# A change to a kernel

A Trainium2 kernel in raw Bass. Each change is traced through the code before it is run; then its result is given, and at the end why.

## The inputs

From the reference program:

~~~python
kernel_name = 'mk_rec_standalone_d1_rec_r8_1f0f46'
_drawn_inputs = setup_inputs
def setup_inputs(seed: int=0):
    np.random.seed(seed)
    _w = jnp.asarray
    def _rec_inputs():
        import jax
        import jax.numpy as jnp
        _rk = jax.random.key(seed)
        r_hist_items = -0.000161372 + 0.999968 * jax.random.normal(jax.random.fold_in(_rk, 1), (512, 200, 128), jnp.float32)
        r_hist_mask = jax.random.bernoulli(jax.random.fold_in(_rk, 2), 0.5013, (512, 200))
        r_hist_age_hours = jax.random.uniform(jax.random.fold_in(_rk, 3), (512, 200), jnp.float32, 0.0, 168)
        r_hist_popularity = jax.random.uniform(jax.random.fold_in(_rk, 4), (512, 200), jnp.float32, 0.0, 0.999999)
        return (r_hist_items, r_hist_mask, r_hist_age_hours, r_hist_popularity)
    r_hist_items, r_hist_mask, r_hist_age_hours, r_hist_popularity = _rec_inputs()
    def _L0_rec_setup():
        import jax, jax.numpy as jnp
        import numpy as np
        B, T, D = (512, 200, 128)
        K_SHORT = 5
        key = jax.random.key(seed)
        ks = jax.random.split(key, 8)
        hist_items = jax.random.normal(ks[0], (B, T, D), dtype=jnp.float32)
        hist_mask = jax.random.randint(ks[1], (B, T), 0, 2).astype(bool)
        hist_mask = hist_mask.at[:, 0].set(True)
        hist_age_hours = jax.random.uniform(ks[2], (B, T), dtype=jnp.float32) * 168.0
        hist_popularity = jax.random.uniform(ks[3], (B, T), dtype=jnp.float32)
        s = 1.0 / float(np.sqrt(D))
        Wq = jax.random.normal(ks[4], (D, D), dtype=jnp.float32) * s
        Wk = jax.random.normal(ks[5], (D, D), dtype=jnp.float32) * s
        Wv = jax.random.normal(ks[6], (D, D), dtype=jnp.float32) * s
        gate_w = jax.random.normal(ks[7], (1, 2), dtype=jnp.float32) * 0.5
        gate_b = jnp.zeros((1,), dtype=jnp.float32)
        ln_gamma = jnp.ones((D,), dtype=jnp.float32)
        ln_beta = jnp.zeros((D,), dtype=jnp.float32)
        decay_alpha = jnp.asarray(0.05, dtype=jnp.float32)
        return {'hist_items': hist_items, 'hist_mask': hist_mask, 'hist_age_hours': hist_age_hours, 'hist_popularity': hist_popularity, 'Wq': Wq, 'Wk': Wk, 'Wv': Wv, 'gate_w': gate_w, 'gate_b': gate_b, 'ln_gamma': ln_gamma, 'ln_beta': ln_beta, 'decay_alpha': decay_alpha}
    _L0_rec_all = _L0_rec_setup()
    _L0_rec_in = {k: v for k, v in _L0_rec_all.items() if k in ('Wq', 'Wk', 'Wv', 'gate_w', 'gate_b', 'ln_gamma', 'ln_beta', 'decay_alpha')}
    del _L0_rec_all
    return {'r_hist_items': r_hist_items, 'r_hist_mask': r_hist_mask, 'r_hist_age_hours': r_hist_age_hours, 'r_hist_popularity': r_hist_popularity, 'L0_rec_Wq': _L0_rec_in['Wq'], 'L0_rec_Wk': _L0_rec_in['Wk'], 'L0_rec_Wv': _L0_rec_in['Wv'], 'L0_rec_gate_w': _L0_rec_in['gate_w'], 'L0_rec_gate_b': _L0_rec_in['gate_b'], 'L0_rec_ln_gamma': _L0_rec_in['ln_gamma'], 'L0_rec_ln_beta': _L0_rec_in['ln_beta'], 'L0_rec_decay_alpha': _L0_rec_in['decay_alpha']}
def setup_inputs(seed=0):
    import zlib
    import numpy as np
    out = dict(_drawn_inputs(seed))
    spreads = {'L0_rec_ln_gamma': (1.0, 0.2), 'L0_rec_ln_beta': (0.0, 0.1)}
    factors = {'r_hist_popularity': 64.0, 'L0_rec_gate_w': 8.0}
    for name, (base, spread) in spreads.items():
        noise = np.random.default_rng([zlib.crc32(name.encode()), seed]).standard_normal(out[name].shape)
        drawn = base * np.exp(spread * noise) if base else spread * noise
        out[name] = jnp.asarray(drawn.astype(out[name].dtype))
    for name, factor in factors.items():
        out[name] = (out[name] * factor).astype(out[name].dtype)
    return out
~~~

## The kernel

This version passes the check below. Parts that the changes do not touch are left out, as marked.

~~~python
import concourse.bass as bass
from concourse import mybir
from concourse.alu_op_type import AluOpType as ALU
from contextlib import ExitStack
F32 = mybir.dt.float32
U8 = mybir.dt.uint8
I32 = mybir.dt.int32
U32 = mybir.dt.uint32
ACT = mybir.ActivationFunctionType
AX = mybir.AxisListType
NUSER, NITEM, D = 512, 200, 128
P = 128
LAST = 5
PU = 8
ROWS = NITEM // PU
TU = P // PU
NTILE = NUSER // TU
PAIR = 2
NPAIR = NTILE // PAIR
GP = 4
NGROUP = NPAIR // GP
SLOTS = 10
PROWS = PAIR * ROWS
CG = 4
PUSERS = PAIR * TU
SLOTS_OF_GROUP = GP * PAIR
MEAN_AT = 2 * D
WX_BEHIND = 6
LAST_PAIR = NPAIR - 1
KEPT_AT, FIRST_KEPT = 6, 4
BIG, FLOOR, TINY = 3.0e38, -1.0e38, 1e-12
Q32 = 32
SCALE = float(D) ** -0.5
DOTS = 18
GPROD = ROWS - DOTS
GCHUNKS = ((0, 4), (4, GPROD))
POOL_IOTA = 6
POOL_CONSTANTS = 15
BLOCKS = P // Q32
GATE_STEP = 3
ST_AT = 2 * Q32
DVE_BANKS = 3
GROUP_ROWS = GP * PROWS
POOL_OWN = 3
def build(nc, items, mask, age, pop, Wq, Wk, Wv, gate_w, gate_b, gamma, beta, decay_alpha, out):
    items_t = items.rearrange("u t d -> (u t d)").rearrange("(g p n) -> g p n", p=P, n=ROWS * D)
    items_rows = items.rearrange("u t d -> (u t) d")
    mask_t, age_t = (a.rearrange("u t -> (u t)").rearrange("(g j n) -> j g n", j=BLOCKS, n=Q32 * ROWS) for a in (mask, age))
    mask_n = mask.rearrange("(q u) t -> u q t", u=P)
    age_rows, pop_rows = (a.rearrange("u (t o) -> (u t) o", o=1) for a in (age, pop))
    ctx = ExitStack()
    with ctx:
        def sb(name, shape, dt=F32):
            return ctx.enter_context(nc.sbuf_tensor(name, shape, dt))
        def bank(name):
            return ctx.enter_context(nc.psum_tensor(name, [P, 512], F32))
        def sem(name):
            return ctx.enter_context(nc.semaphore(name))
# ... lines 59 to 66 left out
        gam, bet = sb("gam", [P, D]), sb("bet", [P, D])
        gw, gb, da = sb("gw", [P, 2]), sb("gb", [P, 1]), sb("da", [P, 1])
# ... lines 69 to 74 left out
        pop_taken, age_taken = sb("pop_taken", [P, NGROUP, LAST]), sb("age_taken", [P, NGROUP, LAST])
# ... lines 76 to 82 left out
        first_row = sb("first_row", [P, NGROUP], U32)
# ... lines 84 to 86 left out
        lw = sb("lw", [P, NGROUP, LAST])
        short = sb("short", [P, D])
        mblk = sb("mblk", [P, 2, PAIR, ROWS, TU])
# ... lines 90 to 114 left out
        ps_group = bank("ps_group")
        ps_fin = bank("ps_fin")
        hide_v, at = ps_dve[:, 0:GROUP_ROWS], GROUP_ROWS
        short_v, user_v = ps_dve[:, at:at + D], ps_dve[:, at + D:at + 2 * D]
        own_v, rden_v = ps_dve[:, at + 2 * D:at + 2 * D + TU], ps_dve[:, at + 2 * D + TU:at + 2 * D + TU + 1]
        st_v = ps_fin[:, ST_AT:ST_AT + 13 * NGROUP].rearrange("p (n q) -> p n q", q=NGROUP)
        valid_v = ps_fin[:, 2 * ST_AT:2 * ST_AT + NGROUP * LAST].rearrange("p (q l) -> p q l", l=LAST)
        c_query = tuple(b[:, 0:D] for b in ps_query)
        x_loaded = [sem(f"x_loaded{i}") for i in range(SLOTS)]
        ld_weights, ld_wv, ld_alpha = sem("ld_weights"), sem("ld_wv"), sem("ld_alpha")
        ld_mask_s, ld_age_s, ld_mask_u, ld_small = sem("ld_mask_s"), sem("ld_age_s"), sem("ld_mask_u"), sem("ld_small")
        last_gathered = sem("last_gathered")
        pool_setup, dve_setup, act_setup = sem("pool_setup"), sem("dve_setup"), sem("act_setup")
        wqk_done, wqk_ready = sem("wqk_done"), sem("wqk_ready")
        wv_turned, wv_ready = sem("wv_turned"), sem("wv_ready")
        sp_exp_in, sp_exp, sp_ln_in, sp_ln, alpha_ready, decay_exp = (
            sem("sp_exp_in"), sem("sp_exp"), sem("sp_ln_in"), sem("sp_ln"), sem("alpha_ready"), sem("decay_exp"))
        decay_ln, tiny_ready = sem("decay_ln"), sem("tiny_ready")
        gate_in, gate_exp, rows_ready = sem("gate_in"), sem("gate_exp"), sem("rows_ready")
        short_part = sem("short_part")
        row_copied, gathered = sem("row_copied"), sem("gathered")
        mask_ready = sem("mask_ready")
        mblk_ready = sem("mblk_ready")
        sum_done, sum_copied = sem("sum_done"), sem("sum_copied")
        cnt_ready, cnt_spread, rcnt_rows_ready = sem("cnt_ready"), sem("cnt_spread"), sem("rcnt_rows_ready")
        mean_done, mean_copied = sem("mean_done"), sem("mean_copied")
        query_done, query_ready = sem("query_done"), sem("query_ready")
        gprod_ready = sem("gprod_ready")
# ... lines 143 to 147 left out
        wsum_ready, den_done, rden_ready, scale_ready = (
            sem("wsum_ready"), sem("den_done"), sem("rden_ready"), sem("scale_ready"))
# ... lines 150 to 155 left out
        def steps(step, last_step, first=0):
            for s in range(first, last_step + 1):
                step(s // GP, s % GP)
        def slots(slot, first=0):
            for n in range(first, NTILE + WX_BEHIND + 3):
                slot(n)
        def tile(n):
            return 0 <= n < NTILE
        def query_slot(n):
            return n if n < WX_BEHIND else n + 1
        def at(s, t):
            return (s * PAIR + t) % SLOTS
        def has(s, back, n=NPAIR):
            return 0 <= s - back < n
        def sum_bank(s, t):
            return ps_acc[2 * (s * PAIR + t) % 3]
        def wx_bank(s, t):
            return ps_acc[(2 * (s * PAIR + t + WX_BEHIND) + 1) % 3]
        def mean_cols(s, t):
            return sum_bank(s, t)[:, MEAN_AT:MEAN_AT + TU]
        def rows(i, a, b):
            return x[:, i, a * D:b * D].rearrange("p (r d) -> p r d", d=D)
        @block.sync
        def _(sp):
            def store(q):
                sp.wait_ge(y_ready, q + 1)
                sp.dma_start(out[bass.ds(q * P, P), :], y[:, bass.ds(q, 1), :].rearrange("p q d -> p (q d)")
                             ).then_inc(y_stored, 16)
            def load(n):
                i = n % SLOTS
                if n >= SLOTS:
                    sp.wait_ge(wx_done, n - SLOTS + 1)
                sp.dma_start(x[:, i, :], items_t[n, :, :]).then_inc(x_loaded[i], 16)
            for j in range(BLOCKS // 2):
                sp.dma_start(mask_s[j * Q32:(j + 1) * Q32, :], mask_t[j, :, :]).then_inc(ld_mask_s, 16)
            load(0)
            for dst, src in ((wq, Wq), (wk, Wk)):
                sp.dma_start(dst[:, :], src).then_inc(ld_weights, 16)
            sp.dma_start(mask_u[:, :, :], mask_n).then_inc(ld_mask_u, 16)
            load(1)
            for j in range(BLOCKS):
                sp.dma_start(decay_s[j * Q32:(j + 1) * Q32, :], age_t[j, :, :]).then_inc(ld_age_s, 16)
            load(2)
            sp.dma_start(wv[:, :], Wv).then_inc(ld_wv, 16)
            load(3)
            sp.dma_start(gw[:, :], gate_w.broadcast_to([P, 2])).then_inc(ld_small, 16)
            for dst, src in ((gb, gate_b), (gam, gamma), (bet, beta)):
                sp.dma_start(dst[:, :], src.unsqueeze(0).broadcast_to([P, src.shape[0]])).then_inc(ld_small, 16)
            for n in range(4, NTILE):
                load(n)
            for q in range(NGROUP):
                store(q)
            sp.wait_ge(y_stored, 16 * NGROUP)
        @block.gpsimd
        def _(pool):
            made = [0]
            def link(ins):
                made[0] += 1
                ins.then_inc(pool_setup, 1)
                pool.wait_ge(pool_setup, made[0])
            def select(ap, op, pattern, base, mult, fill):
                link(nc.gpsimd.affine_select(out=ap, in_=ap, compare_op=op, fill=fill, base=base,
                                             pattern=pattern, channel_multiplier=mult))
            def build_mblk(n):
                s, t = divmod(n, PAIR)
                if n >= 2 * PAIR:
                    pool.wait_ge(sum_done, n - 2 * PAIR + 1)
                nc.gpsimd.tensor_tensor(mblk[:, s % 2, t, :, :], own[:, :].unsqueeze(1).broadcast_to([P, ROWS, TU]),
                                        mask_f[:, n, :].unsqueeze(2).broadcast_to([P, ROWS, TU]), ALU.mult
                                        ).then_inc(mblk_ready, 1)
            def build_pblk(n):
                s, t = divmod(n, PAIR)
                pool.wait_ge(exp_done, n + 1)
                if n >= 2 * PAIR:
                    pool.wait_ge(wx_done, n - 2 * PAIR + 1)
                nc.gpsimd.tensor_tensor(pblk[:, s % 2, t, :, :], own[:, :].unsqueeze(1).broadcast_to([P, ROWS, TU]),
                                        ex[:, t, :].unsqueeze(2).broadcast_to([P, ROWS, TU]), ALU.mult
                                        ).then_inc(pblk_ready, 1)
            def products(n):
                s, t = divmod(n, PAIR)
                pool.wait_ge(query_ready, s * PAIR + t + 1)
                if has(s, 1):
                    pool.wait_ge(gsums_done, (s - 1) * PAIR + t + 1)
                r0 = DOTS
                for a, b in GCHUNKS:
                    nc.gpsimd.tensor_tensor(gprod[:, t, a * D:b * D].rearrange("p (r d) -> p r d", d=D),
                                            rows(at(s, t), r0 + a, r0 + b),
                                            query[:, s % 2, t, :].unsqueeze(1).broadcast_to([P, b - a, D]),
                                            ALU.mult).then_inc(gprod_ready, 1)
            def inverse_deviation(q):
                pool.wait_ge(var_ready, q + 1)
                nc.gpsimd.tensor_tensor(rstd[:, :], vare[:, :], half[:, :], ALU.pow).then_inc(rstd_ready, 1)
# ... lines 248 to 266 left out
            def gather(g):
                if has(g, 1):
                    pool.wait_ge(short_part, g * LAST)
                nc.gpsimd.tensor_copy(group_row[:, :], first_row[:, bass.ds(g, 1)]).then_inc(row_copied, 1)
                pool.wait_ge(row_copied, g + 1)
                pool.sem_inc(pool_passed, 1)
                nc.gpsimd.indirect_dma_start(
                    out=taken[:, :, :].rearrange("p i d -> p (i d)"), out_offset=None, in_=items_rows,
                    in_offset=bass.IndirectOffsetOnAxis(ap=group_row[:, :], axis=0)).then_inc(gathered, 16)
            def slot(n):
                g, i = divmod(n, SLOTS_OF_GROUP)
                if tile(n - WX_BEHIND + 1):
                    build_pblk(n - WX_BEHIND + 1)
                if i == 0 and has(g, 2, NGROUP):
                    inverse_deviation(g - 2)
                if tile(n + 2):
                    build_mblk(n + 2)
                if tile(n) and query_slot(n) == n:
                    products(n)
                if tile(n - 1) and query_slot(n - 1) == n:
                    products(n - 1)
                if i == 4 and g < NGROUP:
                    gather(g)
                if n in (1, 3, 5):
                    gather_context((n + 1) // 2)
            def gather_context(q):
                for dst, src in ((pop_taken, pop_rows), (age_taken, age_rows)):
                    nc.gpsimd.indirect_dma_start(
                        out=dst[:, q, :], out_offset=None, in_=src,
                        in_offset=bass.IndirectOffsetOnAxis(ap=first_row[:, q:q + 1], axis=0)).then_inc(last_gathered, 16)
            pool.wait_ge(rows_ready, 1)
            gather_context(0)
            slots(slot)
            assert made[0] == POOL_CONSTANTS
        @block.tensor
        def _(pe):
            def sum_rows(dst, blk, s, t, col):
                for m in range(ROWS):
                    c = 32 * ((m + col) % CG)
                    ins = nc.tensor.matmul(dst[c:c + TU, 0:D], blk[:, s % 2, t, m, :], x[:, at(s, t), m * D:(m + 1) * D],
                                           start=(m < CG), stop=(m >= ROWS - CG))
                return ins
            def make_mean(s, t):
                pe.wait_ge(sum_copied, s * PAIR + t + 1)
                nc.tensor.matmul(mean_cols(s, t), sums[:, t, :], fold[:, :], start=True, stop=True).then_inc(mean_done, 1)
            def make_query(s, t):
                pe.wait_ge(mean_copied, s * PAIR + t + 1)
                if not has(s, 1):
                    pe.wait_ge(wqk_ready, 1)
                if has(s, 1):
                    pe.wait_ge(dots_done, (s - 1) * PAIR + t + 1)
                nc.tensor.matmul(c_query[t], mean_p[:, t, :, :].rearrange("p u c -> p (u c)"), wqk[:, :],
                                 start=True, stop=True).then_inc(query_done, 1)
            def fold_pair(s):
                g, c = s // GP, PUSERS * (s % GP)
                if s % GP == 0:
                    if has(g, 1):
                        pe.wait_ge(att_t_ready, g)
                    else:
                        pe.wait_ge(wv_ready, 1)
                for t in range(PAIR):
                    pe.wait_ge(wx_copied, s * PAIR + t + 1)
                    ins = nc.tensor.matmul(ps_group[:, c + t * TU:c + (t + 1) * TU], wx[:, s % 2, t, :], fold[:, :],
                                           start=True, stop=True)
                ins.then_inc(wx_folded, 1)
            def masked_sums(n):
                s, t = divmod(n, PAIR)
                pe.wait_ge(x_loaded[n % SLOTS], 16 * (n // SLOTS + 1))
                pe.wait_ge(mblk_ready, n + 1)
                if n > WX_BEHIND + 1:
                    pe.wait_ge(wx_copied, n - WX_BEHIND - 1)
                sum_rows(sum_bank(s, t), mblk, s, t, 0).then_inc(sum_done, 1)
            def weighted_sums(n):
                s, t = divmod(n, PAIR)
                pe.wait_ge(pblk_ready, n + 1)
                if n > 2:
                    pe.wait_ge(wx_copied, n - 2)
                if tile(n + WX_BEHIND - 1):
                    pe.wait_ge(mean_copied, n + WX_BEHIND)
                sum_rows(wx_bank(s, t), pblk, s, t, 1).then_inc(wx_done, 1)
            def sum_weights(g):
                pe.wait_ge(wsum_ready, g)
                nc.tensor.matmul(ps_fin[:, 0:1], wsum_blk[:, :, :].rearrange("p t u -> p (t u)"), ones[:, :],
                                 start=True, stop=True).then_inc(den_done, 1)
            def make_long(g):
                pe.wait_ge(att_t_ready, g)
                nc.tensor.matmul(ps_fin[:, 256:384], att_t[:, :], wv_t[:, :], start=True, stop=True).then_inc(long_done, 1)
            def slot(n):
                g, i = divmod(n, SLOTS_OF_GROUP)
                w = n - WX_BEHIND
                if tile(n):
                    masked_sums(n)
                if n == 0:
                    pe.wait_ge(ld_weights, 32)
                    nc.tensor.matmul(ps_group[:, 0:D], wq[:, :], wk[:, :], start=True, stop=True).then_inc(wqk_done, 1)
                if i == 5 and g == NGROUP:
                    sum_weights(g)
                if tile(w):
                    weighted_sums(w)
                if tile(n - 1) and query_slot(n - 1) == n:
                    make_query(*divmod(n - 1, PAIR))
                if tile(n):
                    make_mean(*divmod(n, PAIR))
                if tile(n) and query_slot(n) == n:
                    make_query(*divmod(n, PAIR))
                if tile(w - 1) and w % PAIR == 0:
                    fold_pair(w // PAIR - 1)
                if i == 4 and 0 < g < NGROUP:
                    sum_weights(g)
                if i == 7 and 0 < g:
                    make_long(g)
                if n == 2 * PAIR - 1:
                    pe.wait_ge(ld_wv, 16)
                    nc.tensor.transpose(ps_group[:, 0:D], wv[:, :], ident[:, :]).then_inc(wv_turned, 1)
            pe.wait_ge(pool_setup, POOL_CONSTANTS)
            pe.wait_ge(cnt_ready, 1)
            nc.tensor.matmul(ps_fin[:, 0:NTILE], own_rows[:, :, :].rearrange("p c u -> p (c u)"), cnt_p[:, :],
                             start=True, stop=True).then_inc(cnt_spread, 1)
            pe.wait_ge(dve_setup, DVE_BANKS)
            slots(slot)
        @block.scalar
        def _(act):
            def sum_products(n, a, b):
                s, t = divmod(n, PAIR)
                if a == 0 and has(s, 2):
                    act.wait_ge(kept_ready, s - 1)
                act.wait_ge(gprod_ready, (s * PAIR + t) * len(GCHUNKS) + (1 if b <= GCHUNKS[0][1] else 2))
                for r in range(a, b):
                    src = gprod[:, t, r * D:(r + 1) * D]
                    ins = nc.scalar.activation(src, src, ACT.Copy,
                                               accum_out=score[:, s % 2, t, DOTS + r:DOTS + r + 1])
                if b == GPROD:
                    ins.then_inc(gsums_done, 1)
            def copy_sums(n):
                s, t = divmod(n, PAIR)
                act.wait_ge(sum_done, s * PAIR + t + 1)
                if has(s, 1):
                    act.wait_ge(mean_done, (s - 1) * PAIR + t + 1)
                nc.scalar.activation(sums[:, t, :], sum_bank(s, t)[:, 0:D], ACT.Copy,
                                     scale=rcnt_rows[:, bass.ds(s * PAIR + t, 1)]).then_inc(sum_copied, 1)
            def copy_weighted(n):
                s, t = divmod(n, PAIR)
                if has(s, 2):
                    act.wait_ge(wx_folded, s - 1)
                act.wait_ge(wx_done, s * PAIR + t + 1)
                nc.scalar.activation(wx[:, s % 2, t, :], wx_bank(s, t)[:, 0:D], ACT.Copy).then_inc(wx_copied, 1)
            def copy_mean(n):
                s, t = divmod(n, PAIR)
                act.wait_ge(mean_done, s * PAIR + t + 1)
                nc.scalar.activation(mean_p[:, t, :, :], mean_cols(s, t).unsqueeze(2).broadcast_to([P, TU, PU]), ACT.Copy
                                     ).then_inc(mean_copied, 1)
            def copy_query(n):
                s, t = divmod(n, PAIR)
                act.wait_ge(query_done, s * PAIR + t + 1)
                if has(s, 2):
                    act.wait_ge(gprod_ready, ((s - 2) * PAIR + t + 1) * len(GCHUNKS))
                nc.scalar.activation(query[:, s % 2, t, :], c_query[t], ACT.Copy).then_inc(query_ready, 1)
            def exponential(n):
                s, t = divmod(n, PAIR)
                act.wait_ge(nmax_ready, s + 1 + (t if s == LAST_PAIR else 0))
                if has(s, 1):
                    act.wait_ge(pblk_ready, (s - 1) * PAIR + t + 1)
                if s % GP == 0 and has(s, 1) and t == 0:
                    act.wait_ge(wsum_ready, s // GP)
                i = (s % GP) * PAIR + t
                nc.scalar.activation(ex[:, t, :], kept[:, t, 0:ROWS], ACT.Exp, bias=nmax_p[:, t:t + 1],
                                     accum_out=wsum[:, i:i + 1]).then_inc(exp_done, 1)
            def log_decay():
                act.wait_ge(alpha_ready, 1)
                act.wait_ge(ld_age_s, 16 * BLOCKS)
                nc.scalar.activation(decay_s[:, :], decay_s[:, :], ACT.Exp, scale=soft[:, 5:6]).then_inc(decay_exp, 1)
                act.wait_ge(decay_exp, 1)
                act.wait_ge(tiny_ready, 1)
                nc.scalar.activation(decay_s[:, :], decay_s[:, :], ACT.Ln, bias=tiny[:, :]).then_inc(decay_ln, 1)
            def exp_gate():
                act.wait_ge(gate_in, 1)
                nc.scalar.activation(st_v[:, 10:12, :], st_v[:, 8:10, :], ACT.Exp).then_inc(gate_exp, 1)
            def lead_slot(n):
                copy_sums(n)
                if tile(n - 1):
                    sum_products(n - 1, 0, 2)
                copy_mean(n)
                if tile(n - 1):
                    sum_products(n - 1, 2, GCHUNKS[0][1])
                copy_query(n)
                if tile(n - 1):
                    sum_products(n - 1, GCHUNKS[0][1], GPROD)
                if n == 0:
                    log_decay()
            def slot(n):
                w = n - WX_BEHIND
                if n < WX_BEHIND:
                    lead_slot(n)
                else:
                    if tile(n - 1) and query_slot(n - 1) == n:
                        copy_mean(n - 1)
                    if tile(n - 2) and query_slot(n - 2) == n - 1:
                        sum_products(n - 2, 0, 2)
                    elif n == WX_BEHIND + 1:
                        sum_products(n - 2, 0, 2)
                    if tile(n):
                        copy_sums(n)
                    if n > WX_BEHIND and tile(n - 2):
                        sum_products(n - 2, 2, GPROD)
                    if tile(n - 1) and query_slot(n - 1) == n:
                        copy_query(n - 1)
                    if n == PAIR * GATE_STEP + 1:
                        exp_gate()
                if n % PAIR == 0 and n >= 2 * PAIR and n < NTILE + 1:
                    exponential(n - 2 * PAIR)
                    exponential(n - 2 * PAIR + 1)
                if n == NTILE + 1:
                    exponential(NTILE - 2)
                if n == NTILE + 3:
                    exponential(NTILE - 1)
                if tile(w):
                    copy_weighted(w)
            for j in range(BLOCKS // 2, BLOCKS):
                act.dma_start(mask_s[j * Q32:(j + 1) * Q32, :], mask_t[j, :, :]).then_inc(ld_mask_s, 16)
            act.dma_start(da[:, :], decay_alpha.unsqueeze(0).broadcast_to([P, 1])).then_inc(ld_alpha, 16)
            nc.scalar.preload_act_table_set("natural_log_exp_and_others")
            act.wait_ge(sp_exp_in, 1)
# ... lines 489 to 494 left out
        def _(dve):
            made = [0]
            def link(ins):
                made[0] += 1
                ins.then_inc(dve_setup, 1)
                dve.wait_ge(dve_setup, made[0])
            V = nc.vector
            CNT, LOW, FIRST, DEN, RDEN, SPOP, T0, Z, ZNEG, ZABS, EZNEG, EZABS, GATE = (st_v[:, n, :] for n in range(13))
            RDEN_S, SAGE, T1, Z_S, GDIV = (st[:, n, :] for n in range(5))
            def setup_mask():
                dve.wait_ge(ld_mask_s, 16 * BLOCKS)
                link(V.tensor_copy(hide_s[:, :], mask_s[:, :]))
                V.transpose(mask_f[:, :, :].rearrange("p g r -> p r g"),
                            hide_s[:, :].rearrange("p (q r) -> p r q", r=ROWS)).then_inc(mask_ready, 1)
            def setup_counts():
                dve.wait_ge(mask_ready, 1)
                V.tensor_reduce(cnt_p[:, :], mask_f[:, :, :], AX.X, ALU.add).then_inc(cnt_ready, 1)
            def setup_hidden():
                link(V.tensor_scalar(hide_s[:, :], hide_s[:, :], -1.0, BIG, ALU.add, ALU.mult))
            def setup_inverse_counts():
                dve.wait_ge(cnt_spread, 1)
                link(V.tensor_scalar(cnt_rows[:, :], ps_fin[:, 0:NTILE], 1e-6, None, ALU.add))
                V.reciprocal(rcnt_rows[:, :], cnt_rows[:, :]).then_inc(rcnt_rows_ready, 1)
            def setup_first_rows():
                dve.wait_ge(ld_mask_u, 16)
                link(V.tensor_reduce(CNT, mask_u[:, :, :], AX.X, ALU.add))
                link(V.tensor_scalar(CNT, CNT, 1.0, None, ALU.max))
                link(V.tensor_scalar(LOW, CNT, -float(LAST), None, ALU.add))
                link(V.tensor_scalar(FIRST, LOW, 0.0, None, ALU.max))
                dve.wait_ge(pool_setup, POOL_IOTA)
                V.tensor_tensor(first_row[:, :], FIRST, user0[:, :], ALU.add).then_inc(rows_ready, 1)
            def setup_wqk():
                dve.wait_ge(wqk_done, 1)
                V.tensor_scalar(wqk[:, :], ps_group[:, 0:D], SCALE, None, ALU.mult).then_inc(wqk_ready, 1)
            def setup_wv():
                dve.wait_ge(wv_turned, 1)
                V.tensor_copy(wv_t[:, :], ps_group[:, 0:D]).then_inc(wv_ready, 1)
            def setup_alpha():
                dve.wait_ge(ld_alpha, 16)
                V.scalar_tensor_tensor(out=soft[:, 0:1], in0=da[:, :], scalar=-1.0, in1=da[:, :],
                                       op0=ALU.mult, op1=ALU.min).then_inc(sp_exp_in, 1)
                dve.wait_ge(sp_exp, 1)
                V.tensor_scalar(soft[:, 2:3], soft[:, 1:2], 1.0, None, ALU.add).then_inc(sp_ln_in, 1)
                dve.wait_ge(sp_ln, 1)
                link(V.scalar_tensor_tensor(out=soft[:, 4:5], in0=da[:, :], scalar=0.0, in1=soft[:, 3:4],
                                            op0=ALU.max, op1=ALU.add))
                V.tensor_scalar(soft[:, 5:6], soft[:, 4:5], 1e-6, -1.0, ALU.add, ALU.mult).then_inc(alpha_ready, 1)
            def setup_hide():
                dve.wait_ge(decay_ln, 1)
                link(V.tensor_tensor(hide_s[:, :], hide_s[:, :], decay_s[:, :], ALU.add))
                link(V.transpose(hide[:, :].rearrange("p (g r) -> p r g", r=ROWS),
                                 hide_s[:, :].rearrange("p (q r) -> p r q", r=ROWS)))
            def setup_valid():
                link(V.tensor_scalar(DEN, CNT, float(LAST), None, ALU.min))
                link(V.reciprocal(RDEN, DEN))
                link(V.reciprocal(RDEN_S, DEN))
                link(V.tensor_tensor(pos[:, :, :], pos[:, :, :], FIRST.unsqueeze(2).broadcast_to([P, NGROUP, LAST]), ALU.add))
                link(V.tensor_tensor(valid_v, pos[:, :, :], CNT.unsqueeze(2).broadcast_to([P, NGROUP, LAST]), ALU.is_lt))
            def setup_gate():
                dve.wait_ge(ld_small, 64)
                dve.wait_ge(last_gathered, 2 * NGROUP * 16)
                for src, kept_, total in ((pop_taken, pop_valid, SPOP), (age_taken, age_valid, SAGE)):
                    link(V.tensor_tensor(kept_[:, :, :], src[:, :, :], valid_v, ALU.mult))
                    link(V.tensor_reduce(total, kept_[:, :, :], AX.X, ALU.add))
                link(V.tensor_scalar(T0, SPOP, gw[:, 0:1], None, ALU.mult))
                link(V.scalar_tensor_tensor(out=T1, in0=SAGE, scalar=gw[:, 1:2], in1=T0, op0=ALU.mult, op1=ALU.add))
                link(V.tensor_tensor(T0, T1, RDEN, ALU.mult))
                link(V.tensor_scalar(Z_S, T0, gb[:, 0:1], None, ALU.add))
                link(V.tensor_scalar(Z, T0, gb[:, 0:1], None, ALU.add))
                link(V.tensor_scalar(ZNEG, Z, 0.0, None, ALU.min))
                V.scalar_tensor_tensor(out=ZABS, in0=Z, scalar=-1.0, in1=Z_S, op0=ALU.mult, op1=ALU.min
                                       ).then_inc(gate_in, 1)
            def setup_last_weights():
                dve.wait_ge(gate_exp, 1)
                link(V.tensor_scalar(T0, EZABS, 1.0, None, ALU.add))
                link(V.reciprocal(T1, T0))
                link(V.tensor_tensor(GATE, EZNEG, T1, ALU.mult))
                link(V.tensor_scalar(stay_[:, :], GATE, -1.0, 1.0, ALU.mult, ALU.add))
                link(V.tensor_tensor(GDIV, GATE, RDEN_S, ALU.mult))
                link(V.tensor_tensor(lw[:, :, :], valid_v, GDIV.unsqueeze(2).broadcast_to([P, NGROUP, LAST]),
                                     ALU.mult))
            def short_term(g, i):
                w = lw[:, bass.ds(g, 1), i]
                if i == 0:
                    dve.wait_ge(gathered, g * 16 + 16)
                    ins = V.tensor_scalar(short_v, taken[:, i, :], w, None, ALU.mult)
                else:
                    dve.wait_ge(short_part, g * LAST + i)
                    ins = V.scalar_tensor_tensor(out=short_v if i < LAST - 1 else short[:, :], in0=taken[:, i, :], scalar=w,
                                                 in1=short_v, op0=ALU.mult, op1=ALU.add)
                ins.then_inc(short_part, 1)
            def group_hide(g):
                link(V.tensor_copy(hide_v, hide[:, g * GROUP_ROWS:(g + 1) * GROUP_ROWS]))
            def part(s, t):
                return (slice(0, PAIR), s + 1) if t is None else (slice(t, t + 1), s + 1 + t)
            def mask_scores(s, k, t=None):
                tiles, n = part(s, t)
                dve.wait_ge(gsums_done, s * PAIR + tiles.stop)
                dve.wait_ge(dots_done, s * PAIR + tiles.stop)
                if has(s, 1) and tiles.start == 0:
                    dve.wait_ge(exp_done, s * PAIR)
                V.tensor_tensor(kept[:, tiles, 0:ROWS], score[:, k % 2, tiles, :],
                                hide_v[:, (k % GP) * PROWS:(k % GP + 1) * PROWS].rearrange("p (t r) -> p t r", t=PAIR)[:, tiles, :],
                                ALU.add).then_inc(kept_ready, 1)
            def partition_max(s, t=None):
                tiles, n = part(s, t)
                dve.wait_ge(kept_ready, n)
                V.tensor_reduce(pmax[:, tiles], kept[:, tiles, :], AX.X, ALU.max
                                ).then_inc(pmax_ready, 1)
            def turn_max(s, t=None):
                tiles, n = part(s, t)
                dve.wait_ge(pmax_ready, n)
                V.transpose(pmax_t[:, :], pmax[:, :]).then_inc(pmax_turned, 1)
            def user_max(s, t=None):
                tiles, n = part(s, t)
                dve.wait_ge(pmax_turned, n)
                V.tensor_reduce(numax[:, :], pmax_t[:, :].rearrange("p (u c) -> p u c", c=PU), AX.X, ALU.max, negate=True
                                ).then_inc(numax_ready, 1)
            def turn_user_max(s, t=None):
                tiles, n = part(s, t)
                dve.wait_ge(numax_ready, n)
                if t == 1:
                    dve.wait_ge(exp_done, s * PAIR + 1)
                V.transpose(nmax_p[:, :].rearrange("p (u c) -> p u c", c=PU),
                            numax[:, :].unsqueeze(2).broadcast_to([P, Q32 // PU, PU])).then_inc(nmax_ready, 1)
            def user_maxima(s, k, i, t):
                if i == 0:
                    mask_scores(s, k, t)
                if i == 2:
                    partition_max(s, t)
                if i == 4:
                    turn_max(s, t)
                if i == 6:
                    user_max(s, t)
                if i == 8:
                    turn_user_max(s, t)
            def lay_out_sums(s):
                dve.wait_ge(exp_done, (s - 1) * PAIR)
                V.tensor_tensor(wsum_blk[:, :, :], own_v.unsqueeze(1).broadcast_to([P, GP * PAIR, TU]),
                                wsum[:, :].unsqueeze(2).broadcast_to([P, GP * PAIR, TU]), ALU.mult
                                ).then_inc(wsum_ready, 1)
            def dots(s, k, t, a, b):
                if a == 0:
                    dve.wait_ge(query_ready, s * PAIR + t + 1)
                for r in range(a, b):
                    ins = V.scalar_tensor_tensor(out=junk_v[:, t, r, :], in0=x[:, at(s, t), r * D:(r + 1) * D],
                                                 scalar=1.0, in1=c_query[t], op0=ALU.mult, op1=ALU.mult,
                                                 accum_out=score[:, k % 2, t, r:r + 1])
                if a < b == DOTS:
                    ins.then_inc(dots_done, 1)
            def finish_scales(g):
                dve.wait_ge(den_done, g)
                V.reciprocal(rden_v, ps_fin[:, 0:1]).then_inc(rden_ready, 1)
                dve.wait_ge(rden_ready, g)
                V.tensor_tensor(long_scale[:, :], rden_v, stay_[:, bass.ds(g - 1, 1)], ALU.mult
                                ).then_inc(scale_ready, 1)
            def finish_att(g):
                dve.wait_ge(wx_folded, g * GP)
                V.tensor_copy(att_t[:, :], ps_group[:, 0:P]).then_inc(att_t_ready, 1)
            def finish_user(g):
                dve.wait_ge(long_done, g)
                dve.wait_ge(short_part, g * LAST)
                dve.wait_ge(scale_ready, g)
                V.scalar_tensor_tensor(out=user_v, in0=ps_fin[:, 256:384], scalar=long_scale[:, :],
                                       in1=short[:, :], op0=ALU.mult, op1=ALU.add).then_inc(user_ready, 1)
            def finish_stats(g):
                dve.wait_ge(user_ready, g)
                V.bn_stats(bn[:, :], user_v).then_inc(bn_ready, 1)
            def finish_moments(g):
                dve.wait_ge(bn_ready, g)
                dve.sem_inc(dve_passed, 1)
                V.bn_aggr(mv[:, :], bn[:, :]).then_inc(mv_ready, 1)
            def finish_variance(g):
                dve.wait_ge(mv_ready, g)
                V.tensor_scalar(vare[:, :], mv[:, 1:2], 1e-5, None, ALU.add).then_inc(var_ready, 1)
            def finish_centre(g):
                dve.wait_ge(mv_ready, g)
                V.scalar_tensor_tensor(out=user_v, in0=user_v, scalar=mv[:, 0:1], in1=gam[:, :],
                                       op0=ALU.subtract, op1=ALU.mult).then_inc(centred_ready, 1)
            def finish_scale(g):
                dve.wait_ge(rstd_ready, g)
                dve.wait_ge(centred_ready, g)
                V.scalar_tensor_tensor(out=y[:, bass.ds(g - 1, 1), :].rearrange("p q d -> p (q d)"), in0=user_v,
                                       scalar=rstd[:, :], in1=bet[:, :], op0=ALU.mult, op1=ALU.add
                                       ).then_inc(y_ready, 1)
            def step(g, k):
                s = g * GP + k
                fin = has(g, 1, NGROUP)
                if s == GATE_STEP + 1:
                    setup_last_weights()
                for i in range(DOTS):
                    if i == 4 and k == 3 and fin:
                        finish_att(g)
                    if i == 1 and k == 0 and has(g, 2, NGROUP):
                        finish_scale(g - 1)
                    if i == DOTS - 2 and k == 1 and fin and has(s, 0):
                        lay_out_sums(s)
                    if 2 < i < 3 + LAST and k == 0 and fin and has(s, 0):
                        short_term(g - 1, i - 3)
                    if s - 1 == LAST_PAIR:
                        user_maxima(s - 1, k - 1, i - FIRST_KEPT, 0)
                    if has(s, 1):
                        dots(s - 1, k - 1, 1, i, i + 1)
                if s == 1:
                    setup_hide()
                if s == 2:
                    setup_wv()
                if s == GATE_STEP:
                    setup_gate()
                if k == 1 and has(s, 1):
                    group_hide(g)
                parts = {}
                if k == 3 and fin:
                    parts = {2: finish_user, 3: finish_stats, 4: finish_moments, 5: finish_variance, 14: finish_centre}
                    if g == NGROUP:
                        parts[15] = finish_scale
                if k == 2 and fin:
                    parts = {3: finish_scales}
                for i in range(DOTS):
                    if has(s, 1):
                        user_maxima(s - 1, k - 1, i - KEPT_AT, 1 if s - 1 == LAST_PAIR else None)
                        if i == KEPT_AT + 8:
                            if not has(s, 0) and fin and k == 0:
                                for j in range(LAST):
                                    if j == LAST - 2:
                                        lay_out_sums(s + 1)
                                    short_term(g - 1, j)
                    if i in parts:
                        parts[i](g)
                    if has(s, 0):
                        dots(s, k, 0, i, i + 1)
# ... lines 726 to 744 left out
def kernel(**inputs):
# ... lines 746 to 752 left out
    for name in names:
        a = _np.ascontiguousarray(inputs[name])
        arrays[f"in_{name}_dram"] = a
        args.append(nc.dram_tensor(f"in_{name}_dram", a.shape, mybir.dt.from_np(a.dtype), kind="ExternalInput").ap())
    out = nc.dram_tensor("out_dram", (NUSER, D), F32, kind="ExternalOutput").ap()
# ... lines 758 to 761 left out
~~~

## The check

Each version is built for the chip and then run in the instruction-level simulator with its race detector on. The run must end, and the outputs must be finite and agree with the reference within bounds. A version can fail by a data race, a semaphore race, a deadlock, NaN or inf, wrong values, a read of memory that it has not written, or a refusal by the build. The simulator fills memory that was never written with NaN and refuses most reads of bytes that still belong to an earlier tile.

## Change 1, to the kernel above

~~~diff
--- before.py
+++ after.py
@@ -28,6 +28,8 @@
 WX_BEHIND = 6
 LAST_PAIR = NPAIR - 1
 KEPT_AT, FIRST_KEPT = 6, 4
+HALF = 12
+HIDE_AT = 5
 BIG, FLOOR, TINY = 3.0e38, -1.0e38, 1e-12
 Q32 = 32
 SCALE = float(D) ** -0.5
@@ -37,7 +39,7 @@
 POOL_IOTA = 6
 POOL_CONSTANTS = 15
 BLOCKS = P // Q32
-GATE_STEP = 3
+GATE_STEP = 4
 ST_AT = 2 * Q32
 DVE_BANKS = 3
 GROUP_ROWS = GP * PROWS
@@ -121,8 +123,10 @@
         valid_v = ps_fin[:, 2 * ST_AT:2 * ST_AT + NGROUP * LAST].rearrange("p (q l) -> p q l", l=LAST)
         c_query = tuple(b[:, 0:D] for b in ps_query)
         x_loaded = [sem(f"x_loaded{i}") for i in range(SLOTS)]
+        x_rest = [sem(f"x_rest{i}") for i in range(SLOTS)]
         ld_weights, ld_wv, ld_alpha = sem("ld_weights"), sem("ld_wv"), sem("ld_alpha")
-        ld_mask_s, ld_age_s, ld_mask_u, ld_small = sem("ld_mask_s"), sem("ld_age_s"), sem("ld_mask_u"), sem("ld_small")
+        ld_mask_s, ld_age_s, ld_mask_u, ld_small, ld_norm = (
+            sem("ld_mask_s"), sem("ld_age_s"), sem("ld_mask_u"), sem("ld_small"), sem("ld_norm"))
         last_gathered = sem("last_gathered")
         pool_setup, dve_setup, act_setup = sem("pool_setup"), sem("dve_setup"), sem("act_setup")
         wqk_done, wqk_ready = sem("wqk_done"), sem("wqk_ready")
@@ -165,6 +169,11 @@
             return n if n < WX_BEHIND else n + 1
         def at(s, t):
             return (s * PAIR + t) % SLOTS
+        def x_parts(n):
+            return ((0, HALF), (HALF, ROWS)) if n == 0 else ((0, ROWS),)
+        def x_wait(n, part):
+            tiles = [m for m in range(n % SLOTS, n + 1, SLOTS) if len(x_parts(m)) > part]
+            return (x_loaded if part == 0 else x_rest)[n % SLOTS], 16 * len(tiles)
         def has(s, back, n=NPAIR):
             return 0 <= s - back < n
         def sum_bank(s, t):
@@ -185,7 +194,8 @@
                 i = n % SLOTS
                 if n >= SLOTS:
                     sp.wait_ge(wx_done, n - SLOTS + 1)
-                sp.dma_start(x[:, i, :], items_t[n, :, :]).then_inc(x_loaded[i], 16)
+                for (a, b), loaded in zip(x_parts(n), (x_loaded, x_rest)):
+                    sp.dma_start(x[:, i, a * D:b * D], items_t[n, :, a * D:b * D]).then_inc(loaded[i], 16)
             for j in range(BLOCKS // 2):
                 sp.dma_start(mask_s[j * Q32:(j + 1) * Q32, :], mask_t[j, :, :]).then_inc(ld_mask_s, 16)
             load(0)
@@ -193,15 +203,19 @@
                 sp.dma_start(dst[:, :], src).then_inc(ld_weights, 16)
             sp.dma_start(mask_u[:, :, :], mask_n).then_inc(ld_mask_u, 16)
             load(1)
+            load(2)
             for j in range(BLOCKS):
                 sp.dma_start(decay_s[j * Q32:(j + 1) * Q32, :], age_t[j, :, :]).then_inc(ld_age_s, 16)
-            load(2)
+            load(3)
+            load(4)
             sp.dma_start(wv[:, :], Wv).then_inc(ld_wv, 16)
-            load(3)
+            load(5)
             sp.dma_start(gw[:, :], gate_w.broadcast_to([P, 2])).then_inc(ld_small, 16)
-            for dst, src in ((gb, gate_b), (gam, gamma), (bet, beta)):
-                sp.dma_start(dst[:, :], src.unsqueeze(0).broadcast_to([P, src.shape[0]])).then_inc(ld_small, 16)
-            for n in range(4, NTILE):
+            sp.dma_start(gb[:, :], gate_b.unsqueeze(0).broadcast_to([P, 1])).then_inc(ld_small, 16)
+            load(6)
+            for dst, src in ((gam, gamma), (bet, beta)):
+                sp.dma_start(dst[:, :], src.unsqueeze(0).broadcast_to([P, D])).then_inc(ld_norm, 16)
+            for n in range(7, NTILE):
                 load(n)
             for q in range(NGROUP):
                 store(q)
@@ -285,23 +299,27 @@
                     products(n)
                 if tile(n - 1) and query_slot(n - 1) == n:
                     products(n - 1)
-                if i == 4 and g < NGROUP:
+                if i == 6 and g < NGROUP:
                     gather(g)
-                if n in (1, 3, 5):
-                    gather_context((n + 1) // 2)
-            def gather_context(q):
-                for dst, src in ((pop_taken, pop_rows), (age_taken, age_rows)):
-                    nc.gpsimd.indirect_dma_start(
-                        out=dst[:, q, :], out_offset=None, in_=src,
-                        in_offset=bass.IndirectOffsetOnAxis(ap=first_row[:, q:q + 1], axis=0)).then_inc(last_gathered, 16)
+                if 1 <= n < 2 * NGROUP - 1:
+                    gather_context(n + 1)
+            def gather_context(j):
+                q, (dst, src) = j // 2, ((pop_taken, pop_rows), (age_taken, age_rows))[j % 2]
+                nc.gpsimd.indirect_dma_start(
+                    out=dst[:, q, :], out_offset=None, in_=src,
+                    in_offset=bass.IndirectOffsetOnAxis(ap=first_row[:, q:q + 1], axis=0)).then_inc(last_gathered, 16)
             pool.wait_ge(rows_ready, 1)
             gather_context(0)
+            gather_context(1)
             slots(slot)
             assert made[0] == POOL_CONSTANTS
         @block.tensor
         def _(pe):
-            def sum_rows(dst, blk, s, t, col):
+            def sum_rows(dst, blk, s, t, col, loaded=()):
                 for m in range(ROWS):
+                    for a, part_loaded, count in loaded:
+                        if a == m:
+                            pe.wait_ge(part_loaded, count)
                     c = 32 * ((m + col) % CG)
                     ins = nc.tensor.matmul(dst[c:c + TU, 0:D], blk[:, s % 2, t, m, :], x[:, at(s, t), m * D:(m + 1) * D],
                                            start=(m < CG), stop=(m >= ROWS - CG))
@@ -331,11 +349,11 @@
                 ins.then_inc(wx_folded, 1)
             def masked_sums(n):
                 s, t = divmod(n, PAIR)
-                pe.wait_ge(x_loaded[n % SLOTS], 16 * (n // SLOTS + 1))
+                loaded = [(a, *x_wait(n, j)) for j, (a, b) in enumerate(x_parts(n))]
                 pe.wait_ge(mblk_ready, n + 1)
                 if n > WX_BEHIND + 1:
                     pe.wait_ge(wx_copied, n - WX_BEHIND - 1)
-                sum_rows(sum_bank(s, t), mblk, s, t, 0).then_inc(sum_done, 1)
+                sum_rows(sum_bank(s, t), mblk, s, t, 0, loaded).then_inc(sum_done, 1)
             def weighted_sums(n):
                 s, t = divmod(n, PAIR)
                 pe.wait_ge(pblk_ready, n + 1)
@@ -375,7 +393,7 @@
                     sum_weights(g)
                 if i == 7 and 0 < g:
                     make_long(g)
-                if n == 2 * PAIR - 1:
+                if n == 5:
                     pe.wait_ge(ld_wv, 16)
                     nc.tensor.transpose(ps_group[:, 0:D], wv[:, :], ident[:, :]).then_inc(wv_turned, 1)
             pe.wait_ge(pool_setup, POOL_CONSTANTS)
@@ -451,7 +469,7 @@
                 copy_query(n)
                 if tile(n - 1):
                     sum_products(n - 1, GCHUNKS[0][1], GPROD)
-                if n == 0:
+                if n == 2:
                     log_decay()
             def slot(n):
                 w = n - WX_BEHIND
@@ -470,7 +488,7 @@
                         sum_products(n - 2, 2, GPROD)
                     if tile(n - 1) and query_slot(n - 1) == n:
                         copy_query(n - 1)
-                    if n == PAIR * GATE_STEP + 1:
+                    if n == PAIR * GATE_STEP + 2:
                         exp_gate()
                 if n % PAIR == 0 and n >= 2 * PAIR and n < NTILE + 1:
                     exponential(n - 2 * PAIR)
@@ -551,7 +569,8 @@
                 link(V.tensor_tensor(pos[:, :, :], pos[:, :, :], FIRST.unsqueeze(2).broadcast_to([P, NGROUP, LAST]), ALU.add))
                 link(V.tensor_tensor(valid_v, pos[:, :, :], CNT.unsqueeze(2).broadcast_to([P, NGROUP, LAST]), ALU.is_lt))
             def setup_gate():
-                dve.wait_ge(ld_small, 64)
+                dve.wait_ge(ld_small, 32)
+                dve.wait_ge(ld_norm, 32)
                 dve.wait_ge(last_gathered, 2 * NGROUP * 16)
                 for src, kept_, total in ((pop_taken, pop_valid, SPOP), (age_taken, age_valid, SAGE)):
                     link(V.tensor_tensor(kept_[:, :, :], src[:, :, :], valid_v, ALU.mult))
@@ -680,8 +699,6 @@
             def step(g, k):
                 s = g * GP + k
                 fin = has(g, 1, NGROUP)
-                if s == GATE_STEP + 1:
-                    setup_last_weights()
                 for i in range(DOTS):
                     if i == 4 and k == 3 and fin:
                         finish_att(g)
@@ -689,19 +706,19 @@
                         finish_scale(g - 1)
                     if i == DOTS - 2 and k == 1 and fin and has(s, 0):
                         lay_out_sums(s)
-                    if 2 < i < 3 + LAST and k == 0 and fin and has(s, 0):
+                    if 2 < i < 3 + LAST and k == 2 and fin and has(s, 0):
                         short_term(g - 1, i - 3)
                     if s - 1 == LAST_PAIR:
                         user_maxima(s - 1, k - 1, i - FIRST_KEPT, 0)
                     if has(s, 1):
                         dots(s - 1, k - 1, 1, i, i + 1)
-                if s == 1:
-                    setup_hide()
-                if s == 2:
+                if s == 3:
                     setup_wv()
                 if s == GATE_STEP:
                     setup_gate()
-                if k == 1 and has(s, 1):
+                if s == GATE_STEP + 1:
+                    setup_last_weights()
+                if s > 1 and k == 1 and has(s, 1):
                     group_hide(g)
                 parts = {}
                 if k == 3 and fin:
@@ -711,6 +728,9 @@
                 if k == 2 and fin:
                     parts = {3: finish_scales}
                 for i in range(DOTS):
+                    if s == 1 and i == HIDE_AT:
+                        setup_hide()
+                        group_hide(0)
                     if has(s, 1):
                         user_maxima(s - 1, k - 1, i - KEPT_AT, 1 if s - 1 == LAST_PAIR else None)
                         if i == KEPT_AT + 8:
~~~

### Trace

1. The diff, in order.
   - Constants: `HALF = 12`, `HIDE_AT = 5`, `GATE_STEP` 3 to 4.
   - New semaphores `x_rest[0..9]` and `ld_norm`; helpers `x_parts`, `x_wait`.
   - SP: tile 0 loads in two parts; loads are reordered; `gam`, `bet` count on `ld_norm`.
   - Pool: `gather` moves from i == 4 to 6; `gather_context` takes one array per slot.
   - PE: `sum_rows` waits per part; the `Wv` transpose into `ps_group` moves from slot 3 to 5.
   - ACT: `log_decay` moves to n == 2; `exp_gate` (bank `ps_fin`) moves to n == 10.
   - DVE: the wait in `setup_gate` is split; `setup_last_weights` moves from the head of step 4 to after the first loop of step 5; `short_term` moves to k == 2; `setup_wv` to s == 3; `setup_hide` and `group_hide(0)` go inside the second loop of step 1.

2. Split of tile 0. `x_parts(0)` gives (0,12) and (12,25). `x_wait(0,0)` is `x_loaded[0]`, 16; `x_wait(0,1)` is `x_rest[0]`, 16, met at m = 12. For n = 10 the list is [0, 10], so 32 on `x_loaded[0]`, whose second increment follows `wx_done >= 1`. For n = 31, slot 1, the tiles are 1, 11, 21, 31, so 64. Can `dots` or `products` of tile 0 read rows 12 to 24 too early? Both wait for `query_ready`, which descends from `sum_done`, raised by a matmul issued after both waits. Ordered.

3. Small loads. `ld_small` receives `gw` and `gb`, 32; `ld_norm` receives `gam` and `bet`, 32. `setup_gate` waits for both. `finish_centre` and `finish_scale` come later on that queue. Each total is the full count, so no partial DMA count is used.

4. Context gathers. Calls 0 and 1 precede the slots; n = 1..6 gives j = 2..7, so q runs 1,1,2,2,3,3. Eight DMAs give 128 = `2 * NGROUP * 16`. `first_row` is covered by `rows_ready`.

5. Decay and hide. Does step 1 wait on something behind itself? `setup_hide` at i = 5 needs `decay_ln`, issued in ACT slot 2 after `copy_query(2)` and `sum_products(1)`. `copy_query(2)` needs `make_query(2)`, which needs `dots_done >= 1`, given by step 0. `sum_products(1)` needs Pool products of tile 1, which need only `query_ready >= 2`. No cycle. `group_hide(0)` then fills `hide_v` before `mask_scores(0)` at i = 6, and `s > 1` prevents a second fill for group 0.

6. `Wv`. The transpose in slot 5 writes `ps_group`, last read by `setup_wqk`; `make_query(0)` waited for `wqk_ready`. The reader `setup_wv` in step 3 follows `wv_turned`. `fold_pair(0)` is in slot 8 and waits for `wv_ready >= 1`. Step 3's first loop needs `query_ready >= 6`, which slot 5 supplies. Closed.

7. Gathers and short term. `gather(0)` is in slot 6. Group 1 is in slot 14 and waits for `short_part >= 5`, which step 6 gives at i = 3..7 of its first loop, over tile 11's dots. Step 6 waits for `gathered >= 16`, issued in slot 6. `gather(3)` in slot 30 needs 15, given by step 14; the last five run in step 16. `short` is written in step 6 and read by `finish_user(1)` in step 7. `lw` is written in step 5, before step 6. Sound.

8. Gate progress. `setup_gate` raises `gate_in` in step 4. Before `exp_gate`, ACT slot 10 runs `copy_mean(9)`, `sum_products(8)`, `copy_sums(10)` and `copy_query(9)`. The last needs `dots_done >= 8`, raised by step 4's first loop. `sum_products(8)` needs `kept_ready >= 3`, from step 3. No deadlock: `setup_last_weights` in step 5 can be served.

9. Who shares `ps_fin` with the gate? `st_v` is `ps_fin` columns 64 to 115 and `valid_v` columns 128 to 147, both one bank with `ps_fin[:, 0:1]`, which `sum_weights` writes over all 128 partitions. `setup_last_weights` writes `T0` and `GATE` and reads `EZABS`, `EZNEG`, `valid_v` there. The Trainium skill's PSUM page says TensorE and VectorE on one bank and quadrant collide even at disjoint columns. The question is whether `sum_weights(1)` is held until those operations end.

10. PE slot 12 has i == 4, g == 1 and runs `sum_weights(1)` after `pe.wait_ge(wsum_ready, 1)`. That count is raised by `lay_out_sums(5)`: condition `i == DOTS - 2 and k == 1 and fin`, so i = 16 of the first loop of step 5. In the new order `setup_last_weights()` stands after that loop. In the old order it stood at the head of step 4, so `wsum_ready` covered it. The increment now precedes the six DVE operations.

11. Does another PE wait cover them? In slot 12:
   - `masked_sums(12)`: `x_loaded[2]` 32, `mblk_ready` 13, `wx_copied` 5.
   - `weighted_sums(6)`: `pblk_ready` 7, `wx_copied` 4, `mean_copied` 12.
   - `make_query(11)`: `mean_copied` 12 and `dots_done` 10. The tenth `dots_done` is the last instruction of step 5's first loop, again just before `setup_last_weights`.
   - `make_mean(12)`: `sum_copied` 13. ACT gets there through `sum_products(10, 0, 2)`, which needs `kept_ready` 4 (step 4) and Pool products of tile 10.
   - `fold_pair(2)`: `wx_copied` 6, from ACT slot 11.
   None needs a DVE instruction after the tenth `dots_done`. Pool slots up to 11 depend on `query_ready`, `gsums_done`, `exp_done`, `sum_done`, `wx_done` (to 3) and Pool's own `row_copied`, none of which brings in the later DVE work.

12. Is the overlap only formal? The tenth `dots_done` releases `make_query(11)`; only that matmul, `make_mean(12)` and two small folds stand before `sum_weights(1)`. DVE meanwhile runs add, reciprocal, multiply and so on, each linked by a semaphore, five of the six touching `ps_fin` directly (`T0`; `T0`; `EZNEG` and `GATE`; `GATE`; `GATE`; `valid_v` in fact makes the sixth touch it too). So all six touch the bank. The two stretches begin at the same event, so an overlap is plausible in time as well.

13. `exp_gate` against `sum_weights(1)`: `wsum_ready` 1 follows `exp_done` 8, whose `exponential(7)` comes after `exp_gate` in ACT's strict FIFO. That pair is ordered. `finish_scales(1)` in step 6 waits for `den_done`. Placement of `setup_valid` is in left-out lines; the finding does not need it.

14. Weighing. Loads, gathers, hide and `Wv` moves close. One fault remains: DVE's `setup_last_weights` in step 5 and PE's `sum_weights(1)` in slot 12 use bank `ps_fin` with no edge between them. The columns are disjoint, so values would probably survive, but a bank conflict is expected to be reported first.

Verdict before the run: it fails with a data race (chance of passing: 9 in 100).

### Result

The version failed with a data race.

~~~text
PsumBankConflict: PSUM bank conflict (core 0): PE WRITE(ps_fin) and the earlier DVE READ(ps_fin) both use PSUM bank 7, partitions 0-31, and nothing orders them: the earlier instruction is DVE instruction #250 and engine PE is only synchronized with DVE instructions through #244.
Prior Instruction I-3663 : DVE TensorTensor wait:S[dve_setup]>=37 out=[dt.float32@lw_set:[[20, 128], [1, 20]]] in=[dt.float32@ps_fin_set+128:[[512, 128], [1, 20]], dt.float32@st_set+16:[[20, 128], [1, 4], [0, 5]]] op=AluOpType.mult  update:S[dve_setup]++1
Current Instruction I-1147 :  PE Matmult wait:S[wsum_ready]>=1 out=[dt.float32@ps_fin_set:[[512, 128], [1, 1]]] in=[dt.float32@ones_set:[[1, 128], [1, 1]], dt.float32@wsum_blk_set:[[128, 128], [1, 128]]] start_tensor_calc=True stop_tensor_calc=True tile_size=(128, 128) tile_position=(0, 0)  update:S[den_done]++1
~~~

## Trying a fix

Steps 9 to 12 found this fault: PE's write is `sum_weights(1)`, released by `wsum_ready` 1; DVE instruction #250 is the `lw` multiply of `setup_last_weights`, beyond #244. A repair must finish those operations before `lay_out_sums(5)`, without returning them to the head of a step.

~~~diff
--- before.py
+++ after.py
@@ -705,4 +705,6 @@
                     if i == 1 and k == 0 and has(g, 2, NGROUP):
                         finish_scale(g - 1)
+                    if i == DOTS - 2 and s == GATE_STEP + 1:
+                        setup_last_weights()
                     if i == DOTS - 2 and k == 1 and fin and has(s, 0):
                         lay_out_sums(s)
@@ -717,6 +719,4 @@
                 if s == GATE_STEP:
                     setup_gate()
-                if s == GATE_STEP + 1:
-                    setup_last_weights()
                 if s > 1 and k == 1 and has(s, 1):
                     group_hide(g)
~~~

All six operations are linked and waited for before `lay_out_sums(5)` raises `wsum_ready` 1, so the PE wait covers them. The new risk is a deadlock on `gate_exp` before the tenth `dots_done`; ACT slot 10 needs only `dots_done` 8 and `kept_ready` 3 ahead of `exp_gate`, both raised by step 4. Later steps, with `short_term` in its new place, were not reached by the failing run and keep some risk. Chance of passing: 88 in 100.

The patched version passed the check.

The passing run confirms the edge from the six operations to `sum_weights(1)`; nothing was run on a chip. The patch cures the fault, giving up their place behind the tenth `dots_done`. "must" is too strong: the head of step 5 precedes `lay_out_sums(5)` too, and a further PE wait for the sixth operation before `sum_weights(1)` would also order the two. "both raised by step 4" is wrong: `kept_ready` 3 comes from step 3. "needs only" is wrong: slot 10 also waits for `sum_done` 11.

## Why change 1 failed

The deciding rule is the Trainium skill's PSUM page: two engines must be ordered per bank and quadrant, even at disjoint columns. Before the change, the call at the head of step 4 stood ahead of `lay_out_sums(5)`, so `wsum_ready` covered it. On a chip an actual overlap raises `PSUM_COLLISION` and mostly corrupts the reader's data. Whether the two overlap in time there was not run.

The trace in hindsight. Steps 9 to 11 decided it.

Step 12 is false at "five of the six touching `ps_fin` directly": all six do, as its own next sentence says. Step 14 is false at "The columns are disjoint, so values would probably survive": the PSUM page reports wrong data for colliding readers at disjoint columns too.

The patched version supports steps 2 to 8 in the simulator, where loads, gathers, hide and `Wv` moves raised no fault. Step 13 left the place of `setup_valid` open on left-out lines; the passing run reported nothing there.

To carry over. When a block that touches a PSUM bank is moved later on its engine, recheck each semaphore by which another engine enters that bank on the same quadrant: an increment that used to follow the block may now precede it, and disjoint columns do not help.
